# Two attention blocks, each followed by a routed mixture of experts

A Trainium2 kernel in raw Bass, and a series of changes to it. Each change is traced through the code, then its result is given.

Python emits one instruction list per engine; `Lane.mark` adds a semaphore increment and `Lane.wait` a wait on a mark already made. `Ring` hands out buffer slots and PSUM banks: `take` waits for the slot's last readers and `give` records them. `run` emits scheduled steps in ascending order and, within a step, by rank, so the ranks decide which mark a later function finds. The first phase overlaps attention, a shared expert and the finding of routed rows, and then 71 blocks of rows pass through selected experts. The second phase splits q and k rows into high and low parts, transposes them to columns, applies windowed attention, and feeds a second set of experts that reuses the SBUF arena.

## The inputs

The reference program's inputs, by name, type and shape:

~~~text
L0_attn_x: float32 [8, 512, 256]
L0_attn_wq: float32 [64, 256]
L0_attn_wk: float32 [64, 256]
L0_attn_wv: float32 [64, 256]
L0_attn_wo: float32 [256, 64]
L0_ffn_gate_w: float32 [8, 256]
L0_ffn_wg: float32 [8, 256, 352]
L0_ffn_wu: float32 [8, 256, 352]
L0_ffn_wd: float32 [8, 352, 256]
L0_ffn_swg: float32 [256, 704]
L0_ffn_swu: float32 [256, 704]
L0_ffn_swd: float32 [704, 256]
L1_attn_Wq: float32 [256, 256]
L1_attn_bq: float32 [256]
L1_attn_Wk: float32 [256, 256]
L1_attn_bk: float32 [256]
L1_attn_Wv: float32 [256, 256]
L1_attn_bv: float32 [256]
L1_attn_Wp: float32 [256, 256]
L1_attn_bp: float32 [256]
L1_ffn_W1: float32 [8, 256, 1024]
L1_ffn_W2: float32 [8, 1024, 256]
L1_ffn_Wg: float32 [256, 8]
L1_ffn_bg: float32 [8]
~~~

## The kernel

This version passes the check below. Parts that the changes do not touch are left out, as marked.

~~~python
from contextlib import ExitStack
import concourse.bass as bass
from concourse import mybir
F32 = mybir.dt.float32
F32R = mybir.dt.float32r
BF16 = mybir.dt.bfloat16
I32 = mybir.dt.int32
ALU = mybir.AluOpType
ACT = mybir.ActivationFunctionType
AX = mybir.AxisListType
P = 128
B, N, E = 8, 512, 256
TPB = N // P
NT = B * TPB
EC = E // P
D0 = 64
NX = 8
TOP0, TOP1 = 2, 1
INTER = 352
SI = 704
HID = 1024
NBLK0 = NT * TOP0 + NX - 1
NBLK1 = NT * TOP1 + NX - 1
H, DH = 16, 16
G = 4
SLOT = 64
EPS = 1e-5
MASKED = -3.0e38
class Lane:
    def __init__(self, sem):
        self.sem, self.count, self.todo, self.seen = sem, 0, [], {}
    def wait(self, *marks):
        for sem, value in marks:
            if self.seen.get(sem.name, 0) < value:
                self.seen[sem.name] = value
                self.todo.append(lambda e, sem=sem, value=value: e.wait_ge(sem, value))
    def do(self, emit):
        self.todo.append(emit)
    def mark(self, emit):
        self.count += 1
        self.todo.append(lambda e: emit(e).then_inc(self.sem, 1))
        return (self.sem, self.count)
    def dma(self, channel, emit):
        channel[1] += 16
        self.todo.append(lambda e: emit(e).then_inc(channel[0], 16))
        return (channel[0], channel[1])
class Ring:
    def __init__(self, slots, readers=None):
        self.slots, self.readers, self.at = slots, {} if readers is None else readers, 0
        self.taken = set()
    def take(self, lane):
        slot = self.slots[self.at % len(self.slots)]
        self.at += 1
        assert slot not in self.taken, slot
        self.taken.add(slot)
        for part in slot if isinstance(slot, tuple) else (slot,):
            lane.wait(*self.readers.get(part, ()))
        return slot
    def give(self, slot, *marks):
        self.taken.remove(slot)
        for part in slot if isinstance(slot, tuple) else (slot,):
            self.readers[part] = marks
def pipeline(n, steps):
    for t in range(n + len(steps) - 1):
        for k in reversed(range(len(steps))):
            if 0 <= t - k < n:
                steps[k](t - k)
def build(nc, a, out):
    ctx = ExitStack()
    with ctx:
        def sb(name, shape, dt=F32):
            return ctx.enter_context(nc.sbuf_tensor(name, shape, dt))
        def sem(name):
            return ctx.enter_context(nc.semaphore(name))
        def channel(name):
            return [sem(name), 0]
        X = sb("X", [P, NT, E])
        ARENA = 32768
        arena_at = nc.sbuf_base
        arena = sb("arena", [P, ARENA])
        def over(name, word, shape, dt):
            return nc.alloc_sbuf_tensor_at(name, shape, dt, offset=arena_at + 4 * word)
# ... lines 83 to 115 left out
        normed = [nc.dram_tensor(f"normed{l}", [NT * P, E], F32, kind="Internal").ap() for l in range(2)]
        resid = nc.dram_tensor("resid", [NT * P, E], F32, kind="Internal").ap()
        results = nc.dram_tensor("results", [NBLK0 * P, E], F32, kind="Internal").ap()
        psum = ctx.enter_context(nc.psum_tensor("psum", [P, 8, 512], F32))
        bank_readers = {}
        def banks(slots):
            return Ring(slots, bank_readers)
# ... lines 123 to 135 left out
        def carve(t, at, *shape):
            n = 1
            for s in shape:
                n *= s
            v = t[:, at:at + n]
            names = "abcd"[:len(shape)]
            if len(shape) > 1:
                v = v.rearrange(f"p ({' '.join(names)}) -> p {' '.join(names)}",
                                **{k: s for k, s in zip(names, shape)})
            return v
        wu0 = carve(arena, 0, NX, EC, 2 * INTER)
        DC = 3
        IC = [P, P, INTER - 2 * P]
        wd0 = carve(arena, 11264, NX, DC, E)
        sgu = carve(arena, 17408, EC, 2, SI)
        SC = [P] * 5 + [SI - 5 * P]
# ... lines 152 to 164 left out
        made = pool.mark(lambda e: e.memset(ident[:, :], 0.0))
        pool.wait(made)
        k_ident = pool.mark(lambda e: e.affine_select(
            out=ident[:, :], in_=ident[:, :], compare_op=ALU.not_equal, fill=1.0, base=0,
# ... lines 169 to 171 left out
        made = pool.mark(lambda e: e.memset(before[:, :], 1.0))
        pool.wait(made)
        pool.do(lambda e: e.affine_select(out=before[:, :], in_=before[:, :], compare_op=ALU.is_gt, fill=0.0,
                                          base=0, pattern=[[1, P]], channel_multiplier=-1))
# ... lines 176 to 182 left out
        made = pool.mark(lambda e: e.iota(token_of[:, 0, 0:1], [[1, 1]], base=0, channel_multiplier=1))
        dve.wait(made)
        dve.do(lambda e: e.tensor_copy(row_no[:, :], token_of[:, 0, 0:1]))
        made = dve.mark(lambda e: e.memset(restart[:, :, :], 1.0))
        dve.wait(made)
        dve.do(lambda e: e.memset(restart[:, :, 0:1], 0.0))
        dve.do(lambda e: e.tensor_scalar(blk_first[:, :], blk_no[:, 0:NT], float(P), None, ALU.mult))
# ... lines 190 to 217 left out
        def norm_stats(b):
            for t in range(b * TPB, (b + 1) * TPB):
                tile_stats(t)
            norm_scale(b)
        def tile_stats(t):
            dve.wait(k_resid[t])
            k_stats[t] = dve.mark(lambda e: e.bn_stats(stats[:, t % (2 * TPB), :], X[:, t, :]))
        def norm_scale(b):
            ts = range(b * TPB, (b + 1) * TPB)
            dve.wait(k_stats[ts[-1]])
            for t in ts:
                m = dve.mark(lambda e, t=t: e.bn_aggr(mv[:, t, :], stats[:, t % (2 * TPB), :]))
            dve.wait(m)
            s = slice(b * TPB, (b + 1) * TPB)
            m = dve.mark(lambda e: e.tensor_scalar(veps[:, s], mv[:, s, 1], EPS, None, ALU.add))
            pool.wait(m)
            k_rstd[b] = pool.mark(lambda e: e.tensor_tensor(rstd[:, s], veps[:, s], minus_half[:, s], ALU.pow))
        def norm_apply(t, dst):
            dve.wait(k_rstd[t // TPB])
            return dve.mark(lambda e: e.tensor_scalar(dst, X[:, t, :], mv[:, t, 0:1], rstd[:, t:t + 1],
                                                      ALU.subtract, ALU.mult))
# ... lines 239 to 241 left out
        def norm_batch(b, ring):
            s = ring.take(dve)
            for t in range(TPB):
                m = norm_apply(b * TPB + t, xn[:, s, t, :])
            return s, m
        def keep_normed(l, b, s, k):
            sp.wait(k)
            return sp.dma(c_norm_out[s], lambda e: e.dma_start(
                normed[l].rearrange("(b t p) c -> p b t c", p=P, t=TPB)[:, b, :, :], xn[:, s, :, :]))
# ... lines 251 to 277 left out
        def a_norm(b):
            st[b]["xn"] = norm_batch(b, xn_ring)
        def a_turn(b):
            s, k = st[b]["xn"]
            xs = xnT_ring.take(act)
            dve.wait(*xnT_ring.readers.get(xs, ()))
            st[b]["xnT"] = xs, transpose_batch(s, k, xnT[:, xs, :, :], tr_banks, xn_ring)
# ... lines 285 to 356 left out
        def gate(l, b, src, ks, ring):
            pe.wait(k_wa, *ks)
            bk = ring.take(pe)
            for t in range(TPB):
                for c in range(EC):
                    emit = lambda e, t=t, c=c: e.matmul(
                        psum[:, bk, t * NX:(t + 1) * NX], src[:, c, t * P:(t + 1) * P], w_gate[:, l, c, :],
                        start=(c == 0), stop=(c == EC - 1))
                    m = pe.mark(emit) if (t, c) == (TPB - 1, EC - 1) else pe.do(emit)
            dve.wait(m)
            k = dve.mark(lambda e: e.tensor_copy(
# ... lines 368 to 370 left out
        def m_norm(b):
            s, k = norm_batch(b, xn_ring)
            st[b]["xn2"] = s, k, keep_normed(0, b, s, k)
        def m_turn(b):
            s, k, kept = st[b]["xn2"]
            st[b]["kept"] = kept
            st[b]["xnT_all"] = transpose_batch(s, k, xnT_all[:, b, :, :], tr_banks, xn_ring, kept)
        def m_gate(b):
            st[b]["gate"] = gate(0, b, xnT_all[:, b, :, :], st[b]["xnT_all"], a_banks)[1]
        found = {}
        def route(l, k_logits, ring, at):
            top, nblk = (TOP0, TOP1)[l], (NBLK0, NBLK1)[l]
            names = ["lg", "sc", "eq", "cand", "hot0", "hot1", "tot", "incl", "slot"]
            v = {n: carve(work, at + 256 * i, NT, NX) for i, n in enumerate(names[:8])}
# ... lines 385 to 387 left out
            def step(emit):
                m = dve.mark(emit)
                dve.wait(m)
                return m
            dve.wait(k_logits, k_const, k_bias)
            if l == 0:
# ... lines 394 to 405 left out
                yield
            else:
                step(lambda e: e.tensor_tensor(v["sc"], logits[:, :, :], each(b_gate[:, :]), ALU.add))
                yield
# ... lines 410 to 424 left out
            if top == 2:
# ... lines 426 to 437 left out
                chosen = v["eq"]
            else:
                chosen = v["hot0"]
            pe.wait(k)
# ... lines 442 to 469 left out
            yield
            first = small[:, 10, 0:NX]
            step(lambda e: e.tensor_tensor(first, upto, n_x, ALU.subtract))
            yield
            step(lambda e: e.tensor_scalar(first, first, float(P), None, ALU.mult))
            yield
            step(lambda e: e.tensor_tensor(tot, tot, first.rearrange("p (x o) -> p x o", o=1).broadcast_to([P, NX, NT]),
                                           ALU.add))
            yield
# ... lines 479 to 481 left out
            ring.give(k_bank, k)
            for j in range(top):
                step(lambda e, j=j: e.tensor_tensor(v["cand"], slot, v[f"hot{j}"], ALU.mult))
                yield
                step(lambda e: e.tensor_reduce(sm(11), v["cand"], AX.X, ALU.add))
                yield
                k_slot = step(lambda e, j=j: e.tensor_copy(slot_of[:, (0, TOP0)[l] + j, :], sm(11)))
                yield
            ends = carve(work, at, nblk, NX)
            step(lambda e: e.tensor_tensor(
                ends, blk_no[:, 0:nblk].rearrange("p (b o) -> p b o", o=1).broadcast_to([P, nblk, NX]),
                upto.rearrange("p (o x) -> p o x", o=1).broadcast_to([P, nblk, NX]), ALU.is_ge))
            yield
            which = carve(work, at + 256 * 3, nblk)
            step(lambda e: e.tensor_reduce(which, ends, AX.X, ALU.add))
            yield
            k_expert = step(lambda e: e.tensor_scalar(blk_expert[:, l, 0:nblk], which, float(NX - 1), None, ALU.min))
            yield
            found["slot", l], found["expert", l] = k_slot, k_expert
        def invert(l, ring, at, kept):
            top, nblk = (TOP0, TOP1)[l], (NBLK0, NBLK1)[l]
            CH, PIECES, LAG = 4, 4, 2
            hot_r = [carve(work, at + i * CH * P // 2, CH * P // 2).bitcast(BF16)
                     .rearrange("p (t r) -> p t r", t=CH) for i in range(PIECES)]
            at_b = at + PIECES * CH * P // 2
            nb = CH * 3 * nblk // 2
            hot_b = [carve(work, at_b + i * nb, nb).bitcast(BF16)
                     .rearrange("p (t k b) -> p t k b", t=CH, k=3) for i in range(PIECES)]
            part = small[:, 0:4, :]
            bk = ring.take(pe)
            piece = Ring(list(range(PIECES)))
            k_slot = found["slot", l]
            dve.wait(*kept)
            last = (top - 1, NT // CH - 1)
            built, produced = [], []
            def product(j, q, s, kc):
                pe.wait(kc)
                for t in range(CH):
                    first, final = (j, q, t) == (0, 0, 0), (j, q, t) == (*last, CH - 1)
                    emit = lambda e, t=t, first=first, final=final: e.matmul(
                        psum[:, bk, 0:3 * nblk], hot_r[s][:, t, :], hot_b[s][:, t, :, :].rearrange("p k b -> p (k b)"),
                        start=first, stop=final)
                    m = pe.mark(emit) if t == CH - 1 else pe.do(emit)
                piece.give(s, m)
                produced.append(m)
            for j in range(top):
                col = (0, TOP0)[l] + j
                dve.wait(k_slot)
                ints = [part[:, i, :].bitcast(I32) for i in range(2)]
                dve.do(lambda e, col=col: e.tensor_scalar(ints[0], slot_of[:, col, :], P - 1, None, ALU.bitwise_and))
                k = dve.mark(lambda e, col=col: e.tensor_scalar(ints[1], slot_of[:, col, :], P.bit_length() - 1, None,
                                                                ALU.arith_shift_right))
                dve.wait(k)
                k = dve.mark(lambda e: e.tensor_copy(part[:, 2:4, :], part[:, 0:2, :].bitcast(I32)))
                dve.wait(k)
                for q in range(NT // CH):
                    s = piece.take(dve)
                    ts = slice(q * CH, (q + 1) * CH)
                    spread = lambda v, n: v.rearrange("p (t o) -> p t o", o=1).broadcast_to([P, CH, n])
                    repeat = lambda v: v.rearrange("p (o n) -> p o n", o=1).broadcast_to([P, CH, v.shape[1]])
                    dve.do(lambda e, s=s, ts=ts: e.tensor_tensor(
                        hot_r[s], repeat(count[:, :]), spread(part[:, 2, ts], P), ALU.is_equal))
                    k = dve.mark(lambda e, s=s, ts=ts: e.tensor_tensor(
                        hot_b[s][:, :, 2, :], repeat(blk_no[:, 0:nblk]), spread(part[:, 3, ts], nblk), ALU.is_equal))
                    dve.wait(k)
                    kb = dve.mark(lambda e, s=s, ts=ts: e.tensor_tensor(
                        hot_b[s][:, :, 0, :], hot_b[s][:, :, 2, :], spread(count[:, ts], nblk), ALU.mult))
                    kc = dve.mark(lambda e, s=s: e.tensor_scalar(
                        hot_b[s][:, :, 1, :], hot_b[s][:, :, 2, :], row_no[:, 0:1], None, ALU.mult))
                    built.append((j, q, s, kc))
                    if len(built) > LAG:
                        product(*built.pop(0))
                    yield
            while built:
                product(*built.pop(0))
            m = produced[-1]
            tile_no, row, taken = (psum[:, bk, i * nblk:(i + 1) * nblk] for i in range(3))
            f = [carve(work, at + i * P, nblk) for i in range(3)]
            dve.wait(m)
            k = dve.mark(lambda e: e.tensor_copy(f[0], row))
            dve.wait(k)
            k = dve.mark(lambda e: e.scalar_tensor_tensor(f[1], tile_no, float(P), f[0], ALU.mult, ALU.add))
            dve.wait(k)
            k_token = dve.mark(lambda e: e.tensor_copy(token_of[:, l, 0:nblk], f[1]))
            if l == 1:
                k = dve.mark(lambda e: e.scalar_tensor_tensor(f[2], taken, -float(2 * NT * P), f[1], ALU.mult, ALU.add))
                dve.wait(k)
                k = dve.mark(lambda e: e.tensor_scalar(f[2], f[2], float(2 * NT * P), None, ALU.add))
                dve.wait(k)
                k_token = dve.mark(lambda e: e.tensor_copy(token_out[:, :], f[2]))
            ring.give(bk, k_token)
            found["token", l] = k_token
        h_banks = banks([(2, 3), (4, 5)])
        y_banks = banks([(0, 1)])
        sil = carve(work, 5120, 2, N)
        aT_s = carve(work, 6656, 3, N)
        sil_ring, aT_ring = Ring([0, 1]), Ring([0, 1, 2])
        NC = len(SC)
        sh = {}
        def s_up(b, c):
# ... lines 582 to 584 left out
            for u in range(2):
                for k in range(EC):
                    emit = lambda e, u=u, k=k: e.matmul(
                        psum[0:w, pair[u], :], sgu[:, k, u, c * P:c * P + w], xnT_all[:, b, k, :],
                        start=(k == 0), stop=(k == EC - 1))
                    m = pe.mark(emit) if k else pe.do(emit)
                if u == 0:
                    mg = m
# ... lines 593 to 601 left out
        def s_down(b, c):
# ... lines 603 to 608 left out
            for t in range(TPB):
                emit = lambda e, t=t: e.matmul(
                    psum[:, ys[t // 2], (t % 2) * E:(t % 2 + 1) * E], aT_s[0:w, q, t * P:(t + 1) * P], sdn[0:w, c, :],
                    start=(c == 0 and t % 2 == 0), stop=(c == NC - 1 and t % 2 == 1), skip_group_check=True)
                m = pe.mark(emit) if t == TPB - 1 else pe.do(emit)
            aT_ring.give(q, m)
            if c == NC - 1:
# ... lines 616 to 623 left out
        def run(todo):
            for step in sorted(todo):
                for _, f, args in sorted(todo[step], key=lambda x: x[0]):
                    f(*args)
        def at(todo, step, rank, f, *args):
            todo.setdefault(step, []).append((rank, f, args))
        def load_attention_weights():
            sp.wait(*[m for marks in qT_readers.readers.values() for m in marks])
            sp.dma(c_wc, lambda e: e.dma_start(w_qkv, a["wqkvT"].rearrange("(c p) n -> p c n", p=P)))
            found["wc"] = sp.dma(c_wc, lambda e: e.dma_start(w_p, a["wpT"].rearrange("(c p) n -> p c n", p=P)))
        def find_rows(l, k_gate, ring, at_route, at_invert, kept):
            yield from route(l, k_gate, ring, at_route)
            yield from invert(l, ring, at_invert, kept)
        finder = []
        def find_some(n):
            if not finder:
                finder.append(find_rows(0, st[B - 1]["gate"], a_banks, 2048, 0, [st[b]["kept"] for b in (B - 2, B - 1)]))
            for _ in range(n):
                next(finder[0], None)
        ab = {}
        A_STEPS = [norm_stats, a_norm, a_turn, a_qkv, a_energy, a_fold, a_out, norm_stats, m_norm, m_turn, m_gate]
        PACE, LEAD = 3, 11
        for b in range(B):
            for k, f in enumerate(A_STEPS):
                at(ab, PACE * b + k, len(A_STEPS) - k, f, b)
            for c in range(NC):
                at(ab, LEAD + NC * b + c, 10, s_up, b, c)
                at(ab, LEAD + NC * b + c + 2, 0, s_down, b, c)
        routed_at = PACE * (B - 1) + len(A_STEPS)
        at(ab, routed_at, 20, load_attention_weights)
        for step in range(routed_at, LEAD + NC * B):
            at(ab, step, 20, find_some, 3)
        run(ab)
        for _ in finder[0]:
            pass
        k_wc, k_expert, k_token = found["wc"], found["expert", 0], found["token", 0]
        def load_rows(l, b, ring, xs, k_all):
            s = ring.take(pool)
            pool.wait(*k_all)
            return s, pool.dma(c_rows[s], lambda e: e.indirect_dma_start(
                out=xs[:, s, :], out_offset=None, in_=normed[l],
                in_offset=bass.IndirectOffsetOnAxis(ap=token_of[:, l, b:b + 1], axis=0)))
        def turn_rows(s, k, xs, xsT, bring, tring, ring):
            pe.wait(k)
            bk = bring.take(pe)
            for c in range(EC):
                emit = lambda e, c=c: e.transpose(psum[:, bk, c * P:(c + 1) * P], xs[:, s, c * P:(c + 1) * P], ident[:, :])
                m = pe.mark(emit) if c else pe.do(emit)
            ring.give(s, m)
            q = tring.take(act)
            act.wait(m)
            k = act.mark(lambda e: e.activation(xsT[:, q, :], psum[:, bk, 0:E], ACT.Copy))
            bring.give(bk, k)
            return q, k
        def keep_result(b, bk, m, y, y_ring, bring):
            s = y_ring.take(dve)
            dve.wait(m)
            k = dve.mark(lambda e: e.tensor_copy(y[:, s, :], psum[:, bk, 0:E]))
            bring.give(bk, k)
            sp.wait(k)
            k = sp.dma(c_res[s], lambda e: e.dma_start(results[b * P:(b + 1) * P, :], y[:, s, :]))
            y_ring.give(s, k)
            return k
        def experts0():
# ... lines 688 to 691 left out
            aT = carve(work, 6848, 2, DC * P)
            rx, rt, ry, rh, ra = Ring([0, 1, 2]), Ring([0, 1]), Ring([0, 1, 2]), Ring([0, 1]), Ring([0, 1])
            t_banks, u_banks, o_banks = banks([4, 5]), banks([(0, 1), (2, 3)]), banks([6, 7])
            it = [dict() for _ in range(NBLK0)]
            k_done = {}
            all_normed = [k_token] + [st[b]["kept"] for b in (B - 2, B - 1)]
            def load(b):
                if b < 3:
                    pool.wait(k_resid[NT - 1])
                it[b]["xs"] = load_rows(0, b, rx, xs, all_normed)
            def turn(b):
                if b == 0:
                    act.wait(k_resid[NT - 1])
                it[b]["xsT"] = turn_rows(*it[b]["xs"], xs, xsT, t_banks, rt, rx)
# ... lines 706 to 709 left out
                def emit_up(e):
                    x = e.value_load(blk_expert[0:1, 0, b:b + 1], min_val=0, max_val=NX - 1)
                    for u in range(2):
                        for c in range(EC):
                            m = e.matmul(psum[:, pair[u], 0:INTER], xsT[:, q, c * P:(c + 1) * P],
                                         wu0[:, bass.ds(x, 1), c, u * INTER:(u + 1) * INTER],
                                         start=(c == 0), stop=(c == EC - 1))
                    return m
# ... lines 718 to 726 left out
            def turn_h(b):
# ... lines 728 to 730 left out
                for c in range(DC):
                    emit = lambda e, c=c: e.transpose(psum[0:IC[c], bk, c * P:(c + 1) * P],
                                                      hsil[:, s, c * P:c * P + IC[c]], ident[:, :])
                    m = pe.mark(emit) if c == DC - 1 else pe.do(emit)
                rh.give(s, m)
                q = ra.take(dve)
# ... lines 737 to 745 left out
                def emit_down(e):
                    x = e.value_load(blk_expert[0:1, 0, b:b + 1], min_val=0, max_val=NX - 1)
                    for c in range(DC):
                        m = e.matmul(psum[:, bk, 0:E], aT[0:IC[c], q, c * P:(c + 1) * P],
                                     wd0[0:IC[c], bass.ds(x, 1), c, :], start=(c == 0), stop=(c == DC - 1))
                    return m
# ... lines 752 to 755 left out
            pipeline(NBLK0, [load, lambda b: None, turn, up, turn_h, down])
            return list(k_done.values()), it[NBLK0 - 1]["done"]
        k_res0, k_experts0 = experts0()
        def fetch(t, j):
            s = got_ring.take(pool)
            pool.wait(*k_res0)
            k = pool.dma(c_gath[s], lambda e: e.indirect_dma_start(
                out=c_got[:, s, :], out_offset=None, in_=results,
                in_offset=bass.IndirectOffsetOnAxis(ap=slot_of[:, j, t:t + 1], axis=0)))
            got[t, j] = s, k
        def add_fetched(t, j):
            s, k = got[t, j]
            dve.wait(k, k_resid[t])
            k = dve.mark(lambda e: e.scalar_tensor_tensor(
                X[:, t, :], c_got[:, s, :], top_w[:, j, t:t + 1], X[:, t, :], ALU.mult, ALU.add))
            got_ring.give(s, k)
            k_resid[t] = k
        got, got_ring = {}, Ring([0, 1])
        ROWS_S, ROWS_T = 3 * DH, 3 * DH + 2
        NG = H // G
        q_rowsv = q_rows[:, :, :, :].rearrange("p s t (h f) -> p s t h f", f=SLOT)
        k_rowsv = k_rows[:, :, :].rearrange("p t (h f) -> p t h f", f=SLOT)
        v32 = carve(arena, 20480, 2, TPB, H, 2 * DH)
        pT = carve(arena, 24576, 4, G, 3 * P)
        qk = carve(work, 4096, 2, 2 * E)
        masked = carve(work, 5120, 2 * 3 * P // 2).bitcast(BF16).rearrange("p (s n) -> p s n", s=2)
        masked_ring = Ring([0, 1])
        oT = carve(work, 5632, N)
        o = carve(work, 6144, TPB, E)
        oT2 = carve(work, 7168, EC, N)
        mx = small[:, 0:4, :].rearrange("p a b -> p (a b)").rearrange("p (s t h) -> p s t h", s=2, t=TPB)
        rec = small[:, 4, 0:TPB * G].rearrange("p (t g) -> p t g", t=TPB)
        s_banks = banks([0, 1, 2, 3, 4, 5, 6])
        O_BANK = banks([7])
        qkv_ring, pT_ring = Ring([0, 1]), Ring([0, 1, 2, 3])
        q_ring, k_ring, v_ring = Ring([0, 1]), Ring([0]), Ring([0, 1])
        o_ring, oT_ring, oT2_ring, rec_ring = (Ring([0]) for _ in range(4))
        ct = [dict() for _ in range(B)]
        un = [dict() for _ in range(B * NG)]
        def window(i):
            return max(i - 1, 0) * P, min(i + 2, TPB) * P
        act.wait(k_experts0)
        dve.wait(k_experts0)
        def fill_pads():
            pool.wait(k_experts0)
            for v in (k_rowsv, q_rowsv[:, 0], q_rowsv[:, 1]):
                made = pool.mark(lambda e, v=v: e.memset(v[:, :, :, ROWS_S:].bitcast(F32), 0.0))
            pool.do(lambda e: e.memset(v32[:, :, :, :, DH + 1:], 0.0))
            pool.wait(made)
            pool.do(lambda e: e.memset(v32[:, :, :, :, DH:DH + 1], 1.0))
            k_pads = pool.mark(lambda e: e.memset(k_rowsv[:, :, :, ROWS_S:ROWS_T].bitcast(F32), 1.0))
            act.wait(k_pads)
            dve.wait(k_pads)
        def c_norm(b, *tiles):
            if tiles[0] == 0:
                ct[b]["xn_slot"] = xn_ring.take(dve)
            s = ct[b]["xn_slot"]
            for t in tiles:
                k = norm_apply(b * TPB + t, xn[:, s, t, :])
            ct[b]["xn"] = s, k
        def c_turn(b):
            s, k = ct[b]["xn"]
            pool.wait(k, k_bias)
            t0 = b * TPB
            kb = pool.mark(lambda e: e.tensor_tensor(
                X[:, t0:t0 + TPB, :], X[:, t0:t0 + TPB, :],
                b_p[:, :].rearrange("p (o c) -> p o c", o=1).broadcast_to([P, TPB, E]), ALU.add))
            for t in range(TPB):
                k_resid[t0 + t] = kb
            xs = xnT_ring.take(act)
            dve.wait(*xnT_ring.readers.get(xs, ()))
            ct[b]["xnT"] = xs, transpose_batch(s, k, xnT[:, xs, :, :], s_banks, xn_ring)
        def c_qkv(b, t):
            xs, ks = ct[b]["xnT"]
# ... lines 830 to 835 left out
            for bk, n0, n1 in ((bqk, 0, 2 * E), (bv, 2 * E, 3 * E)):
                for c in range(EC):
                    emit = lambda e, bk=bk, n0=n0, n1=n1, c=c: e.matmul(
                        psum[:, bk, 0:n1 - n0], xnT[:, xs, c, t * P:(t + 1) * P], w_qkv[:, c, n0:n1],
                        start=(c == 0), stop=(c == EC - 1))
                    m = pe.mark(emit) if c else pe.do(emit)
                if bk == bqk:
                    mqk = m
# ... lines 844 to 849 left out
            dve.wait(m)
            heads = lambda v: v.rearrange("p (h d) -> p h d", d=DH)
            kv_done = dve.mark(lambda e: e.tensor_tensor(
                v32[:, vs, t, :, 0:DH], heads(psum[:, bv, 0:E]), heads(b_qkv[:, 2 * E:3 * E]), ALU.add))
            s_banks.give(bv, kv_done)
            q_in, k_in = heads(qk[:, s, 0:E]), heads(qk[:, s, E:2 * E])
            parts = lambda v: v[:, :, 0:3 * DH].rearrange("p h (s d) -> p h s d", d=DH)
            twice = lambda v: v.rearrange("p h (o d) -> p h o d", o=1).broadcast_to([P, H, 2, DH])
            qv, kv = parts(q_rowsv[:, qs, t, :, :]), parts(k_rowsv[:, t, :, :])
            act.wait(k)
            act.do(lambda e: e.activation(qv[:, :, 0:3:2, :], twice(q_in), ACT.Copy))
# ... lines 861 to 863 left out
        def c_low(b, t):
            s, q_in, k_in, qv, kv, ka = ct[b]["hi", t]
            dve.wait(ka)
            dve.do(lambda e: e.tensor_tensor(qv[:, :, 1, :], q_in, qv[:, :, 0, :].bitcast(F32), ALU.subtract))
            kd = dve.mark(lambda e: e.tensor_tensor(kv[:, :, 2, :], k_in, kv[:, :, 0, :].bitcast(F32), ALU.subtract))
            qkv_ring.give(s, ka, kd)
            ct[b]["rows"] = ka, kd
        def rows_to_cols(src, p, dst, lane):
            bk = s_banks.take(pe)
            for t in range(TPB):
                emit = lambda e, t=t: e.transpose(psum[:, bk, t * P:(t + 1) * P], src(t).bitcast(F32), ident[:, :])
                m = pe.mark(emit) if t == TPB - 1 else pe.do(emit)
            lane.wait(m)
            if lane is act:
                k = act.mark(lambda e: e.activation(dst[:, p, :], psum[:, bk, :], ACT.Copy))
            else:
                k = dve.mark(lambda e: e.tensor_copy(dst[:, p, :], psum[:, bk, :]))
            s_banks.give(bk, k)
            return m, k
        def u_cols(u, of, i):
# ... lines 884 to 886 left out
            pe.wait(*ct[b]["rows"])
            lane = act if of == "k" else dve
            lane.wait(*cols_readers.get(g, ()))
            if of == "k":
                m, k = rows_to_cols(lambda t: k_rows[:, t, p * P:(p + 1) * P], p, kT, lane)
                if p == H // 2 - 1:
                    k_ring.give(ct[b]["k"], m)
            else:
                m, k = rows_to_cols(lambda t: q_rows[:, qs, t, p * P:(p + 1) * P], p, qT, lane)
            un[u].setdefault("cols", []).append(k)
        cols_readers = {}
        def u_scores(u, i, hd):
# ... lines 899 to 904 left out
            m = pe.mark(lambda e: e.matmul(
                psum[:, bk, 0:w], qT[r:r + ROWS_S, p, i * P:(i + 1) * P], kT[r:r + ROWS_S, p, lo:hi],
                start=True, stop=True))
            js = masked_ring.take(dve)
# ... lines 909 to 915 left out
        def u_maxima(u):
            b, g = divmod(u, NG)
            qs = ct[b]["q"]
            m_in = mx[:, b % 2, :, G * g:G * g + G]
            rows_of = q_rowsv[:, qs, :, G * g:G * g + G, :]
            dve.wait(un[u]["mx"])
            k = dve.mark(lambda e: e.tensor_scalar(rows_of[:, :, :, ROWS_S], m_in, -1.0, None, ALU.mult))
            dve.wait(k)
            k = dve.mark(lambda e: e.scalar_tensor_tensor(
                rows_of[:, :, :, ROWS_S + 1], m_in, -1.0, rows_of[:, :, :, ROWS_S].bitcast(F32), ALU.mult, ALU.subtract))
            un[u]["maxima"] = k
        def u_cols_again(u, i):
            b, g = divmod(u, NG)
            p = 2 * g + i
            qs = ct[b]["q"]
            pe.wait(un[u]["maxima"])
            m, k = rows_to_cols(lambda t: q_rows[:, qs, t, p * P:(p + 1) * P], p, qT, act)
            if p == H // 2 - 1:
                q_ring.give(qs, m)
            un[u].setdefault("cols2", []).append(k)
        def u_exp(u, j, hd):
            b, g = divmod(u, NG)
# ... lines 938 to 945 left out
            m = pe.mark(lambda e: e.matmul(
                psum[:, bk, 0:w], kT[r:r + ROWS_T, p, j * P:(j + 1) * P], qT[r:r + ROWS_T, p, lo:hi],
                start=True, stop=True))
            act.wait(m)
# ... lines 950 to 966 left out
        def u_values(u, j):
# ... lines 968 to 975 left out
            for hh in range(G):
                emit = lambda e, hh=hh: e.matmul(
                    psum[32 * hh:32 * hh + 32, bk, lo:hi], v32[:, vs, j, G * g + hh, :], pT[:, s, hh, 0:hi - lo],
                    start=(j == 0), stop=(j == TPB - 1), skip_group_check=True)
                m = pe.mark(emit) if hh == G - 1 else pe.do(emit)
            pT_ring.give(s, m)
            if j == TPB - 1:
# ... lines 983 to 989 left out
        def u_out(u):
# ... lines 991 to 993 left out
            for t in range(TPB):
                emit = lambda e, t=t: e.transpose(psum[:, bk, t * P:(t + 1) * P], oT[:, t * P:(t + 1) * P], ident[:, :])
                m = pe.mark(emit) if t == TPB - 1 else pe.do(emit)
            oT_ring.give(0, m)
            if g == 0:
# ... lines 999 to 1001 left out
            dve.wait(m)
            k = dve.mark(lambda e: e.reciprocal(rec, v[:, :, :, DH]))
            dve.wait(k)
            k = dve.mark(lambda e: e.tensor_tensor(
                o[:, :, G * DH * g:G * DH * (g + 1)].rearrange("p t (h d) -> p t h d", h=G), v[:, :, :, 0:DH],
                rec.rearrange("p t (h i) -> p t h i", i=1).broadcast_to([P, TPB, G, DH]), ALU.mult))
            s_banks.give(bk, k)
            rec_ring.give(0, k)
            ct[b]["o"] = k
        def c_project(b, c):
# ... lines 1012 to 1015 left out
            for t in range(TPB):
                emit = lambda e, t=t: e.transpose(
                    psum[:, bk, t * P:(t + 1) * P], o[:, t, c * P:(c + 1) * P], ident[:, :])
                m = pe.mark(emit) if t == TPB - 1 else pe.do(emit)
            act.wait(m)
            k = act.mark(lambda e: e.activation(oT2[:, c, :], psum[:, bk, :], ACT.Copy))
# ... lines 1022 to 1025 left out
        def c_residual(b, half):
            pe.wait(ct[b]["oT2"])
            bk = s_banks.take(pe)
            for t in (2 * half, 2 * half + 1):
                for c in range(EC):
                    emit = lambda e, t=t, c=c: e.matmul(
                        psum[:, bk, (t % 2) * E:(t % 2 + 1) * E], oT2[:, c, t * P:(t + 1) * P], w_p[:, c, :],
                        start=(c == 0), stop=(c == EC - 1))
                    m = pe.mark(emit) if t % 2 and c else pe.do(emit)
            t0 = b * TPB + 2 * half
            dve.wait(m, k_resid[t0])
# ... lines 1037 to 1048 left out
        def d_norm(b, *tiles):
            c_norm(b, *tiles)
            if tiles[-1] == TPB - 1:
                s, k = ct[b]["xn"]
                ct[b]["xn4"] = s, k, keep_normed(1, b, s, k)
        def d_turn(b):
            s, k, ct[b]["kept"] = ct[b]["xn4"]
            xs = xnT_ring.take(act)
            dve.wait(*xnT_ring.readers.get(xs, ()))
            ct[b]["xnT4"] = xs, transpose_batch(s, k, xnT[:, xs, :, :], s_banks, xn_ring, ct[b]["kept"])
        def d_gate(b):
            xs, ks = ct[b]["xnT4"]
            m, ct[b]["gate"] = gate(1, b, xnT[:, xs, :, :], ks, s_banks)
            xnT_ring.give(xs, m)
        k_w = {}
        def load_expert(x):
            sp.wait(*arena_free(x))
            sp.dma(c_w1[x], lambda e: e.dma_start(w1[:, x, :, :], a["w1"][x].rearrange("(c p) n -> p c n", p=P)))
            k_w[x] = sp.dma(c_w1[x], lambda e: e.dma_start(w2[:, x, :, :], a["w2"][x].rearrange("(c p) n -> p c n", p=P)))
        def arena_free(x):
            if x < 2:
                return q_ring.readers[x]
            if x == 2:
                return k_ring.readers[0]
            if x in (3, 4):
                return cols_readers[NG - 1]
            return v_ring.readers[0] + v_ring.readers[1] + (ct[B - 1]["projected"] if x == NX - 1 else ())
        NU = B * NG
        cc = {}
        LOW = 0.6
        R_COLS, R_EXP, R_VAL, R_AGAIN, D_AGAIN, R_OUT, R_PROJ, D_PROJ, R_QKV = 1.7, 1.5, 1.8, 2.9, 1, 2.7, 1.7, 1, 3.6
        PRE = 4 * NG
        for b in range(B):
            s0 = (b - 1) * PRE - 1
            for i in range(TPB * TOP0):
                t, j = b * TPB + i // TOP0, i % TOP0
                at(cc, s0 - 1 + i, 9, fetch, t, j)
                at(cc, s0 + i, 8, add_fetched, t, j)
                if j == TOP0 - 1:
                    at(cc, s0 + i, 8.5, tile_stats, t)
            if b == 0:
                at(cc, s0 + 8, 9, fill_pads)
            at(cc, s0 + 7, 9, norm_scale, b)
            at(cc, s0 + 8, 7, c_norm, b, 0, 1)
            at(cc, s0 + 9, 7, c_norm, b, 2, 3)
            at(cc, s0 + 10, 1.6, c_turn, b)
            for t in range(TPB):
                at(cc, s0 + 11 + t, R_QKV, c_qkv, b, t)
                at(cc, s0 + 12 + t, LOW, c_low, b, t)
        for u in range(NU):
            b, g = divmod(u, NG)
            for n, (of, i) in enumerate((("k", 0), ("k", 1), ("q", 0), ("q", 1))):
                at(cc, 4 * u - 2, n + R_COLS, u_cols, u, of, i)
            for i in range(TPB):
                for hd in range(G):
                    at(cc, 4 * u + i, hd, u_scores, u, i, hd)
                    at(cc, 4 * (u + 1) + i + 1, hd + R_EXP, u_exp, u, i, hd)
                at(cc, 4 * (u + 1) + i + 3, R_VAL, u_values, u, i)
            at(cc, 4 * (u + 1), -1, u_maxima, u)
            for i in range(2):
                at(cc, 4 * (u + 1), R_AGAIN + i * D_AGAIN, u_cols_again, u, i)
            at(cc, 4 * (u + 1) + 7, R_OUT, u_out, u)
            if g == NG - 1:
                s1 = 4 * (u + 1) + 8
                for c in range(EC):
                    at(cc, s1, R_PROJ + D_PROJ * c, c_project, b, c)
                for half in range(TPB // 2):
                    at(cc, s1 + 1, R_PROJ + D_PROJ * half, c_residual, b, half)
                for t in range(TPB):
                    at(cc, s1 + 1 + t // 2, 8, tile_stats, b * TPB + t)
# ... lines 1119 to 1135 left out
        def experts1():
# ... lines 1137 to 1141 left out
            y = carve(work, 6400, 3, E)
            rx, rt, rh, ra, rr, ry = (Ring(list(range(n))) for n in (3, 2, 2, 2, 4, 3))
            x_banks, u_banks, t_banks, o_banks = banks([6]), banks([(0, 1), (2, 3)]), banks([(4, 5)]), banks([7])
            it = [dict() for _ in range(NBLK1)]
            k_done = {}
            kept = [k_token1, k_expert1, ct[B - 1]["stored"]] + [ct[b]["kept"] for b in (B - 2, B - 1)]
            HC = HID // P
            def load(b):
                it[b]["xs"] = load_rows(1, b, rx, xs, kept)
            def load_residual(b):
                s = rr.take(pool)
                it[b]["xr"] = s, pool.dma(c_xrow[s], lambda e: e.indirect_dma_start(
                    out=xr[:, s, :], out_offset=None, in_=resid,
                    in_offset=bass.IndirectOffsetOnAxis(ap=token_of[:, 1, b:b + 1], axis=0)))
            def turn(b):
                it[b]["xsT"] = turn_rows(*it[b]["xs"], xs, xsT, x_banks, rt, rx)
# ... lines 1158 to 1161 left out
                def emit_up(e):
                    x = e.value_load(blk_expert[0:1, 1, b:b + 1], min_val=0, max_val=NX - 1)
                    for u in range(2):
                        for c in range(EC):
                            m = e.matmul(psum[:, pair[u], :], xsT[:, q, c * P:(c + 1) * P],
                                         w1[:, bass.ds(x, 1), c, u * N:(u + 1) * N],
                                         start=(c == 0), stop=(c == EC - 1))
                    return m
# ... lines 1170 to 1177 left out
            def turn_h(b):
# ... lines 1179 to 1181 left out
                for c in range(HC):
                    emit = lambda e, c=c: e.transpose(psum[:, pair[c // 4], (c % 4) * P:(c % 4 + 1) * P],
                                                      h[:, s, c * P:(c + 1) * P], ident[:, :])
                    m = pe.mark(emit) if c % 4 == 3 else pe.do(emit)
                    if c == 3:
                        m0 = m
# ... lines 1188 to 1199 left out
                def emit_down(e):
                    x = e.value_load(blk_expert[0:1, 1, b:b + 1], min_val=0, max_val=NX - 1)
                    for c in range(HC):
                        m = e.matmul(psum[:, bk, 0:E], hT[:, q, c * P:(c + 1) * P], w2[:, bass.ds(x, 1), c, :],
                                     start=(c == 0), stop=(c == HC - 1))
                    return m
# ... lines 1206 to 1219 left out
            pipeline(NBLK1, [load, lambda b: None, lambda b: (turn(b), load_residual(b)), up, turn_h, down])
            return list(k_done.values())
        sp.wait(*experts1())
        @block.tensor
        def _(e):
            for f in pe.todo:
                f(e)
        @block.scalar
        def _(e):
            for f in act.todo:
                f(e)
        @block.vector
        def _(e):
            for f in dve.todo:
                f(e)
        @block.gpsimd
        def _(e):
            for f in pool.todo:
                f(e)
        @block.sync
        def _(e):
            for f in sp.todo:
                f(e)
def kernel(**inputs):
# ... lines 1244 to 1262 left out
    aps = {k[3:]: nc.dram_tensor(k, v.shape, mybir.dt.from_np(v.dtype), kind="ExternalInput").ap()
           for k, v in arrays.items()}
    out = nc.dram_tensor("out", arrays["in_x"].shape, F32, kind="ExternalOutput").ap()
# ... lines 1266 to 1268 left out
~~~

## The check

Each version is built for the chip and then run in the instruction-level simulator with its race detector on. The run must end, and the outputs must be finite and agree with the reference within bounds. A version can fail by a data race (a PSUM bank conflict among them), a semaphore race, a deadlock, NaN or inf, wrong values, a read of memory that it has not written, or a refusal by the build. The simulator fills memory that was never written with NaN and refuses most reads of bytes that still belong to an earlier tile.

## Change 1, to the kernel above

~~~diff
--- before.py
+++ after.py
@@ -642,7 +642,7 @@
                 next(finder[0], None)
         ab = {}
         A_STEPS = [norm_stats, a_norm, a_turn, a_qkv, a_energy, a_fold, a_out, norm_stats, m_norm, m_turn, m_gate]
-        PACE, LEAD = 3, 11
+        PACE, LEAD = 3, 10
         for b in range(B):
             for k, f in enumerate(A_STEPS):
                 at(ab, PACE * b + k, len(A_STEPS) - k, f, b)
@@ -652,7 +652,7 @@
         routed_at = PACE * (B - 1) + len(A_STEPS)
         at(ab, routed_at, 20, load_attention_weights)
         for step in range(routed_at, LEAD + NC * B):
-            at(ab, step, 20, find_some, 3)
+            at(ab, step, 20, find_some, 2)
         run(ab)
         for _ in finder[0]:
             pass
@@ -1076,7 +1076,7 @@
         NU = B * NG
         cc = {}
         LOW = 0.6
-        R_COLS, R_EXP, R_VAL, R_AGAIN, D_AGAIN, R_OUT, R_PROJ, D_PROJ, R_QKV = 1.7, 1.5, 1.8, 2.9, 1, 2.7, 1.7, 1, 3.6
+        R_COLS, R_EXP, R_VAL, R_AGAIN, D_AGAIN, R_OUT, R_PROJ, D_PROJ, R_QKV = 1.7, 1.5, 0.8, 2.9, 1, 2.7, 1.7, 1, 3.6
         PRE = 4 * NG
         for b in range(B):
             s0 = (b - 1) * PRE - 1
~~~

The change starts s_up and s_down one step earlier through LEAD, advances the finder twice instead of three times per step, and lowers u_values' rank R_VAL to 0.8. Two things are to be checked: whether every s_up is still emitted after the m_turn that fills its part of xnT_all, and whether every u_values is emitted after the u_exp calls that fill its pT slot.

`m_turn` is entry 9 of `A_STEPS`, so `at(ab, PACE * b + k, ...)` puts it at step 3b + 9. `s_up(b, c)` stands at `LEAD + NC * b + c`, now 10 + 6b + c with NC = 6. For c = 0 the gap is 1 + 3b, never less than one step, and `run` emits whole steps in ascending order. Each read of `xnT_all[:, b, k, :]` is therefore emitted after its fill. `s_down` moves along and stays two steps behind its `s_up`. The slower finder is drained by `for _ in finder[0]:` before `found["token", 0]` is read.

`u_exp(u, i, hd)` stands at step 4(u + 1) + i + 1 with ranks 1.5 to 4.5, and `u_values(u, i)` at 4(u + 1) + i + 3. Ranks sort only inside one step, so 0.8 cannot carry `u_values` back over two steps. When it reaches `pT_ring.give(s, m)`, only the work of i and i + 1 is outstanding, because `u_exp` for i + 2 ranks at least 1.5 in that step. Four slots cover this.

Verdict: it passes the check.

Result: the version passed the check.

## Change 2, on top of change 1

~~~diff
--- before.py
+++ after.py
@@ -794,18 +794,17 @@
         un = [dict() for _ in range(B * NG)]
         def window(i):
             return max(i - 1, 0) * P, min(i + 2, TPB) * P
+        pool.wait(k_experts0)
         act.wait(k_experts0)
         dve.wait(k_experts0)
-        def fill_pads():
-            pool.wait(k_experts0)
-            for v in (k_rowsv, q_rowsv[:, 0], q_rowsv[:, 1]):
-                made = pool.mark(lambda e, v=v: e.memset(v[:, :, :, ROWS_S:].bitcast(F32), 0.0))
-            pool.do(lambda e: e.memset(v32[:, :, :, :, DH + 1:], 0.0))
-            pool.wait(made)
-            pool.do(lambda e: e.memset(v32[:, :, :, :, DH:DH + 1], 1.0))
-            k_pads = pool.mark(lambda e: e.memset(k_rowsv[:, :, :, ROWS_S:ROWS_T].bitcast(F32), 1.0))
-            act.wait(k_pads)
-            dve.wait(k_pads)
+        pool.do(lambda e: e.memset(v32, 0.0))
+        pool.do(lambda e: e.memset(q_rows[:, :, :, :].bitcast(F32), 0.0))
+        k_pads = pool.mark(lambda e: e.memset(k_rows[:, :, :].bitcast(F32), 0.0))
+        pool.wait(k_pads)
+        pool.do(lambda e: e.memset(v32[:, :, :, :, DH:DH + 1], 1.0))
+        k_pads = pool.mark(lambda e: e.memset(k_rowsv[:, :, :, ROWS_S:ROWS_T].bitcast(F32), 1.0))
+        act.wait(k_pads)
+        dve.wait(k_pads)
         def c_norm(b, *tiles):
             if tiles[0] == 0:
                 ct[b]["xn_slot"] = xn_ring.take(dve)
@@ -1086,8 +1085,6 @@
                 at(cc, s0 + i, 8, add_fetched, t, j)
                 if j == TOP0 - 1:
                     at(cc, s0 + i, 8.5, tile_stats, t)
-            if b == 0:
-                at(cc, s0 + 8, 9, fill_pads)
             at(cc, s0 + 7, 9, norm_scale, b)
             at(cc, s0 + 8, 7, c_norm, b, 0, 1)
             at(cc, s0 + 9, 7, c_norm, b, 2, 3)
~~~

The change replaces the scheduled fill_pads with memsets of the whole of v32, q_rows and k_rows, emitted before the attention schedule is built. Two things are to be checked: whether the k_experts0 wait covers every earlier use of the bytes under these three buffers, and whether the ones in v32 and k_rows land after the zero fills and before act and dve pass k_pads.

`emit_up` reads `wu0`, `emit_down` reads `wd0`, `s_up` reads `sgu` and `s_down` reads `sdn`, all on PE. `k_experts0` is `it[NBLK0 - 1]["done"]`, the mark of block 70, the last one in the pipeline. The Trainium skill's TensorE page states that matmuls complete in program order, so with block 70 done no earlier weight read is outstanding. `pool.wait(k_experts0)` stands ahead of all the memsets, which covers the bytes.

The pool lane zeroes `v32`, `q_rows` and `k_rows`, marks the last fill, waits for it, writes ones into `v32`, then ones into `k_rowsv` with a second mark. The skill's GPSIMD page says each core takes its own 16 partitions of every instruction in turn, and an instruction completes when all eight cores have drained their writes. The unmarked fills thus precede the ones on every core, and the second mark covers the ones in `v32`. The name `k_pads` is rebound before `act.wait(k_pads)` and `dve.wait(k_pads)`, so both pass only after the ones. PE reads the rows behind `ct[b]["rows"]`, marks made after those waits.

Verdict: it passes the check.

Result: the version passed the check.

## Change 3, on top of change 1

~~~diff
--- before.py
+++ after.py
@@ -1086,8 +1086,6 @@
                 at(cc, s0 + i, 8, add_fetched, t, j)
                 if j == TOP0 - 1:
                     at(cc, s0 + i, 8.5, tile_stats, t)
-            if b == 0:
-                at(cc, s0 + 8, 9, fill_pads)
             at(cc, s0 + 7, 9, norm_scale, b)
             at(cc, s0 + 8, 7, c_norm, b, 0, 1)
             at(cc, s0 + 9, 7, c_norm, b, 2, 3)
~~~

The change removes the schedule entry for fill_pads, leaving the function defined. Two things are to be checked: whether every column of q_rows and k_rows that rows_to_cols transposes is written before it is read, and whether column DH of v32 holds ones and the columns after it hold zeros when u_values reads them.

`parts` cuts `qv` and `kv` at `0:3 * DH`, so these views reach columns 0 to 47 of each 64-column slot; `u_maxima` adds q's columns 48 and 49. Columns 48 to 63 of `k_rowsv` belonged to `fill_pads`, whose schedule entry is deleted. `rows_to_cols` transposes `k_rows[:, t, p * P:(p + 1) * P]`, two whole slots with their pads.

Those pads keep the arena's older content. Two q slots, `k_rows`, `qT` and `kT`, 4096 words each in the order of `arena_free`, fill the 20480 words below `v32`. Tile 3 of `k_rows` thus starts at word 11264, where `wd0` starts. Expert 0's third chunk lies 512 words further and uses `IC[2]` = 96 partitions. Partitions 96 to 127 there hold no weights, only the simulator's NaN. `u_cols(2, "k", 0)`, with p = 4, carries them into PSUM at step 6.

`v32` is a second fault, since it loses its ones and zeros, but `u_values` first reads it at step 7. The attention phase gets NaN.

Verdict: it produces NaN or inf.

Result: the version produced NaN or inf.

~~~text
NonfiniteError: psum has 1024 nan elements, 1.5625%
~~~
